# Decoder block: latent attention, context-driven mixing and routed top-two experts

A Trainium2 kernel in raw Bass, and a series of changes to it. Each change is traced through the code, then its result is given.

The kernel runs in raw Bass: each engine follows its own program, and counting semaphores alone order one engine against another. Attention walks 64 head-and-batch units in eight laps; each lap but the last folds the next head pair's weights into `m_sb` and `n_sb`, the latter double-buffered by slot, and the output tiles multiply `mixT` by `n_sb` and are added into `resid`. A mixing phase then builds token-mixing weights from the context, normalises again, transposes each row tile through `bank[4]` into `xT4`, and computes router logits into `bank[5]`. The last phase ranks tokens, scatters them by expert, and runs routed and shared experts. The `latents`, `late` and `last` tensor groups are stacked over the same SBUF bytes, so each tensor also depends on the last use of what lay beneath it.

## The inputs

The reference program's inputs, by name, type and shape:

~~~text
x: float32 [4, 512, 512]
ctx_1024: float32 [4, 512, 256]
L0_attn_W_DKV_w: float32 [128, 512]
L0_attn_W_DKV_b: float32 [128]
L0_attn_W_UK_w: float32 [2048, 128]
L0_attn_W_UK_b: float32 [2048]
L0_attn_W_UV_w: float32 [2048, 128]
L0_attn_W_UV_b: float32 [2048]
L0_attn_W_KR_w: float32 [64, 128]
L0_attn_W_KR_b: float32 [64]
L0_attn_W_DQ_w: float32 [384, 512]
L0_attn_W_DQ_b: float32 [384]
L0_attn_W_UQ_w: float32 [2048, 384]
L0_attn_W_UQ_b: float32 [2048]
L0_attn_W_QR_w: float32 [64, 128]
L0_attn_W_QR_b: float32 [64]
L0_attn_W_O_w: float32 [512, 2048]
L0_attn_W_O_b: float32 [512]
L0_xattn_Wq: float32 [128, 256]
L0_xattn_bq: float32 [128]
L0_xattn_Wk: float32 [128, 256]
L0_xattn_bk: float32 [128]
L0_ffn_router_w: float32 [8, 512]
L0_ffn_wg: float32 [8, 512, 352]
L0_ffn_wu: float32 [8, 512, 352]
L0_ffn_wd: float32 [8, 352, 512]
L0_ffn_sg: float32 [512, 704]
L0_ffn_su: float32 [512, 704]
L0_ffn_sd: float32 [704, 512]
~~~

## The kernel

This version passes the check below. Parts that the changes do not touch are left out, as marked.

~~~python
from contextlib import ExitStack
import concourse.bass as bass
from concourse import mybir
from concourse.alu_op_type import AluOpType as ALU
ACT = mybir.ActivationFunctionType
AX = mybir.AxisListType
F32 = mybir.dt.float32
F32R = mybir.dt.float32r
U32 = mybir.dt.uint32
I32 = mybir.dt.int32
P = 128
B, S, D = 4, 512, 512
QT = S // P
TT = B * QT
KD = D // P
H, DH = 16, 128
KVC, QC = 128, 384
KQ = QC // P
C = 256
KC = C // P
E, EH, NSH = 8, 352, 2
NE = E + NSH
KH = 3
HW = [128, 128, EH - 256]
EW = KD * 2 * EH + KH * D
LEAST = 2
SLOT_TILES = 2 * TT + E * LEAST
LN_EPS = 1e-5
GATE_EPS = 1e-20
SCALE = float(DH) ** -0.5
PACK = QC + KVC + KVC + D
O_UQ, O_UK, O_UV, O_WO = 0, QC, QC + KVC, QC + 2 * KVC
UNITS = H * B
LAP = 2 * B
LAPS = UNITS // LAP
FILL = -(-SLOT_TILES // (LAPS - 1))
FOLDS = {3: ("N", 0), 4: ("M", 0), 5: ("M", 1), 6: ("N", 1)}
def decoder_kernel(nc, x, proj_w, proj_b, heads_w, uq_b, uv_b, o_b, ctx_t, qk_w, qk_b,
# ... lines 39 to 41 left out
    sorted_dram = nc.dram_tensor("sorted_rows", [(LAPS - 1) * FILL * P, D], F32, kind="Internal").ap()
    routed_dram = sorted_dram
    with ExitStack() as life:
        def sb(name, shape, dt=F32, stack=life):
            return stack.enter_context(nc.sbuf_tensor(name, shape, dt))
        def sem(name):
            return life.enter_context(nc.semaphore(name))
        resid = sb("resid", [P, TT, D])
        ident = sb("ident", [P, P])
        zero_rows = sb("zero_rows", [P, D])
        stats = sb("stats", [P, 2, QT, 6])
        moments = sb("moments", [P, 2, QT, 2])
        rstd = sb("rstd", [P, 2, QT])
        vareps = sb("vareps", [P, 2, QT])
        neg_half = sb("neg_half", [P, QT])
        routw = sb("routw", [P, KD, E])
        negmax = sb("negmax", [P, 8])
        rowsum = sb("rowsum", [P, 8])
        rowinv = sb("rowinv", [P, 8])
        latents = ExitStack()
        ckvT = sb("ckvT", [P, 2, B * S], F32R, latents)
        ckv = sb("ckv", [P, B, 2, QT, KVC], F32R, latents)
        n_sb = sb("n_sb", [P, 2, 2, 2, D], F32R, latents)
        cqT = sb("cqT", [P, 2, KQ, B * S], F32R, latents)
        pack = sb("pack", [P, PACK], F32, latents)
        m_sb = sb("m_sb", [P, 2, 2, QC], F32R, latents)
        qb_now = sb("qb_now", [P, 2], F32, latents)
        uqb = sb("uqb", [P, H], F32, latents)
        uvb = sb("uvb", [P, H], F32, latents)
        ob_cols = sb("ob_cols", [P, KD], F32, latents)
        ob_wide = pack[:, 0:KD * P]
        ob_row = pack[:, KD * P:KD * P + D]
        early = ExitStack()
        projw_raw = sb("projw_raw", [P, KD, D], F32, early)
        projw = sb("projw", [P, 2, KD, D], F32R, early)
        projb = sb("projb", [P, 1 + KQ], F32, early)
        xnT1 = sb("xnT1", [P, 2, 2, KD, S], F32R, early)
        xn1 = sb("xn1", [P, QT, D], F32, early)
        early.close()
        mid = ExitStack()
        qT = sb("qT", [P, 2, 2, S], F32R, mid)
        probs = sb("probs", [P, QT, S], F32, mid)
        pT = sb("pT", [P, 2, 2, QT, S], F32R, mid)
        mixT = sb("mixT", [P, 2, 2, 2, S], F32R, mid)
        mid.close()
        latents.close()
        late = ExitStack()
        xn4 = sb("xn4", [P, TT, D], F32, late)
        xT4 = sb("xT4", [P, QT, KD, P], F32, late)
        xn3 = sb("xn3", [P, QT, D], F32, late)
        ctx_raw = sb("ctx_raw", [P, 2, KC, S], F32, late)
        ctxT = sb("ctxT", [P, 2, KC, S], F32R, late)
        qkw_raw = sb("qkw_raw", [P, KC, 2 * P], F32, late)
        qkw = sb("qkw", [P, 2, KC, 2 * P], F32R, late)
        qkb = sb("qkb", [P, 2], F32, late)
        qk3 = sb("qk3", [P, 2, 2, S], F32R, late)
        probs3 = sb("probs3", [P, QT, S], F32, late)
        pT3 = sb("pT3", [P, 2, 2, QT, S], F32R, late)
        xnT3 = sb("xnT3", [P, 2, 2, KD, S], F32R, late)
        late.close()
        last = ExitStack()
        last.enter_context(nc.sbuf_tensor("xn4_kept", [P, TT, D], F32))
        rows = sb("rows", [P, D], F32, last)
        silu_g = sb("silu_g", [P, EH], F32, last)
        hid = sb("hid", [P, EH], F32, last)
        y_out = sb("y_out", [P, D], F32, last)
        xT = sb("xT", [P, 2, KD, P], F32R, last)
        (logit, gate, pick, pick0, pick1, expert_no, tile_floor, rank, sum_a,
         sum_b) = (sb(f"grid{i}", [P, TT, E], F32, last) for i in range(10))
        ew_raw = sb("ew_raw", [P, EW], F32, last)
        ew = sb("ew", [P, 2, 2, EW], F32R, last)
        hidT = sb("hidT", [P, 2, KH, P], F32R, last)
        picked = sb("picked", [P, 2, 2, D], F32, last)
        grid_i = sb("grid_i", [P, 2, TT, E], I32, last)
        top = sb("top", [P, TT, 8], F32, last)
        topi = sb("topi", [P, TT, 8], U32, last)
        topf = sb("topf", [P, TT, 8], F32, last)
        col16 = sb("col16", [P, TT], F32, last)
        col16b = sb("col16b", [P, TT], F32, last)
        tiles_of = sb("tiles_of", [P, E], F32, last)
        ends_a = sb("ends_a", [P, E], F32, last)
        ends_b = sb("ends_b", [P, E], F32, last)
        first_f = sb("first_f", [P, E + 1], F32, last)
        first_i = sb("first_i", [P, E + 1], I32, last)
        base = sb("base", [P, E], F32, last)
        choice_gate = sb("choice_gate", [P, 2, TT], F32, last)
        choice_slot = sb("choice_slot", [P, 2, TT], F32, last)
        choice_row = sb("choice_row", [P, 2, TT], U32, last)
        tri = sb("tri", [P, P], F32, last)
        ones4 = sb("ones4", [P, P], F32, last)
        last.close()
        bank = [life.enter_context(nc.psum_tensor(f"bank{i}", [P, D], F32)) for i in range(8)]
        def trio(stage):
            return sem(f"{stage}_product"), sem(f"{stage}_high"), sem(f"{stage}_split")
        projw_loaded = sem("projw_loaded")
        bias_loaded = sem("bias_loaded")
        x_loaded = [sem(f"x_loaded{b}") for b in range(B)]
        ident_zero = sem("ident_zero")
        ident_ready = sem("ident_ready")
        var_ready = sem("var_ready")
        rstd_ready = sem("rstd_ready")
        vec_step = sem("vec_step")
        pack_loaded = sem("pack_loaded")
        fold_product, fold_high, fold_split = trio("fold")
        projw_high = sem("projw_high")
        projw_split = sem("projw_split")
        norm1_ready = sem("norm1_ready")
        proj_product, proj_high, proj_split = trio("proj")
        ob_spread = sem("ob_spread")
        ob_product = sem("ob_product")
        ob_ready = sem("ob_ready")
        obias_added = sem("obias_added")
        turned = sem("turned")
        turned_high = sem("turned_high")
        turned_low = sem("turned_low")
        att_product, att_high, att_split = trio("att")
        scores_ready = sem("scores_ready")
        negmax_ready = sem("negmax_ready")
        exp_done = sem("exp_done")
        rowinv_ready = sem("rowinv_ready")
        probs_begun = sem("probs_begun")
        probs_ready = sem("probs_ready")
        out_ready = sem("out_ready")
        out_added = sem("out_added")
        mixw_loaded = sem("mixw_loaded")
        ctx_loaded = [sem("ctx_loaded0"), sem("ctx_loaded1")]
        mixw_high = sem("mixw_high")
        ctx_high = sem("ctx_high")
        ctx_split = sem("ctx_split")
        norm3_ready = sem("norm3_ready")
        mix_product, mix_high, mix_split = trio("mix")
        scores3_ready = sem("scores3_ready")
# ... lines 174 to 180 left out
        rows4_turned = sem("rows4_turned")
        rows4_taken = sem("rows4_taken")
        norm4_ready = sem("norm4_ready")
        logits_ready = sem("logits_ready")
        gate_shift = sem("gate_shift")
        gate_exp = sem("gate_exp")
# ... lines 187 to 210 left out
        def mm3(pe, acc, lhs, rhs, first, final):
            pe.matmul(acc, lhs[1], rhs[0], start=first, stop=False)
            pe.matmul(acc, lhs[0], rhs[1], start=False, stop=False)
            return pe.matmul(acc, lhs[0], rhs[0], start=False, stop=final)
        def both(t, *index):
            return t[(slice(None), 0) + index], t[(slice(None), 1) + index]
        def f32(ap):
            return ap.bitcast(F32)
        ALL = slice(None)
# ... lines 220 to 228 left out
        PER_LAP = LAP * (QT + 2) + len(FOLDS)
        assert splits["T", 2 * LAP, 0] - splits["T", LAP, 0] == PER_LAP
        def split_no(kind, unit, s, lap):
            return splits[kind, unit, s] + PER_LAP * lap
        def has(unit):
            return 0 <= unit < UNITS
        def fold_of(u):
            return FOLDS.get(u % LAP) if 0 <= u < UNITS - LAP else None
        def outs_of(u, s):
            if s % 2 == 0 or u < 3:
                return None
            bb, i = ((u - 3) // 2, s // 2) if u % 2 else ((u - 4) // 2, 2 + s // 2)
            return (bb, i) if 0 <= bb < UNITS // 2 else None
# ... lines 242 to 334 left out
        def none(*_):
            pass
        mix_no = {}
        def count_mix(kind):
            return lambda *step: mix_no.update({(kind,) + step: len(mix_no) + 1})
        mixing(none, lambda b: [count_mix("project")(b, i) for i in range(2)], none, none, count_mix("turn"), none, none,
               none, count_mix("rows3"), none, none, none, none, none)
        def split_bank(n):
            return bank[2 + n % 2]
# ... lines 344 to 351 left out
        def hold(eng, s, value):
            if not isinstance(value, int) or value > 0:
                eng.wait_ge(s, value)
        def first_unit(eng, e):
            least = LEAST * e if isinstance(e, int) else LEAST
            return TT + eng.value_load(first_i[0:1, bass.ds(e, 1)], min_val=least, max_val=SLOT_TILES)
# ... lines 358 to 362 left out
            def expert(e, before):
                start, stop = first_unit(eng, e), first_unit(eng, e + 1)
                unit(start, (e + 1) % 2, e % 2, "routed", None, before, TT - 1, opens=e + 1)
                with eng.Fori(start + 1, stop) as n:
                    unit(n, (e + 1) % 2, (e + 1) % 2, "routed", None, "routed", None)
# ... lines 368 to 377 left out
        @block.sync
        def _(sp):
            def load_x(b):
                sp.dma_start(resid[:, QT * b:QT * (b + 1), :], xv[:, QT * b:QT * (b + 1), :]).then_inc(x_loaded[b], 16)
            def load_head(h):
                sp.dma_start(pack[:], heads_w[h]).then_inc(pack_loaded, 16)
            load_x(0)
            for dst, src in ((projb, proj_b), (uqb, uq_b), (uvb, uv_b), (ob_cols, o_b)):
                sp.dma_start(dst[:], src).then_inc(bias_loaded, 16)
            load_head(0)
            for b in range(1, B):
                load_x(b)
            sp.wait_ge(fold_product, 2)
            load_head(1)
            sp.wait_ge(fold_product, 4)
            load_head(2)
            sp.wait_ge(zero_ready, 1)
            def lap(pair, another=True):
                sp.wait_ge(att_product, splits["F", 4, 0] + PER_LAP * (pair - 1))
                load_head(2 * pair + 1)
                with sp.Fori((pair - 1) * FILL, (pair - 1) * FILL + FILL) as i:
                    sp.dma_start(sorted_dram[bass.ds(i * P, P), :], zero_rows[:]).then_inc(zeroed, 16)
                if another:
                    sp.wait_ge(att_product, splits["F", 6, 0] + PER_LAP * (pair - 1))
                    load_head(2 * pair + 2)
            with sp.Fori(1, LAPS - 1) as pair:
                lap(pair)
            lap(LAPS - 1, another=False)
            sp.wait_ge(att_product, splits["Q", UNITS - 1, 0])
            sp.dma_start(qkw_raw[:], qk_w).then_inc(mixw_loaded, 16)
            sp.dma_start(qkb[:], qk_b).then_inc(mixw_loaded, 16)
            sp.dma_start(routw[:], router_w).then_inc(rout_loaded, 16)
            for b in range(B):
                if b >= 2:
                    sp.wait_ge(ctx_split, b - 1)
                sp.dma_start(ctx_raw[:, b % 2, :, :], ctx_t[:, :, b * S:(b + 1) * S]).then_inc(ctx_loaded[b % 2], 16)
            def load_rows(n, src):
                hold(sp, x_product, n)
                sp.dma_start(rows[:], src).then_inc(rows_loaded, 16)
            def sorted_rows(n):
                return sorted_dram[bass.ds((n - TT) * P, P), :]
            sp.wait_ge(norm4_ready, TT)
            sp.wait_ge(logits_ready, TT)
            load_rows(0, xn4[:, 0, :])
            with sp.Fori(1, TT) as n:
                load_rows(n, xn4[:, bass.ds(n, 1), :].rearrange("p o d -> p (o d)"))
            sp.wait_ge(slots_ready, 1)
            sp.wait_ge(scattered, 16 * 2 * TT)
            stop = first_unit(sp, E)
            load_rows(TT, sorted_dram[0:P, :])
            with sp.Fori(TT + 1, stop) as n:
                load_rows(n, sorted_rows(n))
            load_rows(stop, xn4[:, 0, :])
            with sp.Fori(1, TT) as t:
                load_rows(stop + t, xn4[:, bass.ds(t, 1), :].rearrange("p o d -> p (o d)"))
            sp.wait_ge(stored, 16 * TT)
        @block.gpsimd
        def _(pool):
            norms = [0]
            def inverse_std(which=0):
                norms[0] += 1
                pool.wait_ge(var_ready, norms[0])
                pool.tensor_tensor(rstd[:, which], vareps[:, which], neg_half[:], ALU.pow).then_inc(rstd_ready, 1)
            pool.memset(zero_rows[:], 0.0).then_inc(zero_ready, 1)
            pool.memset(neg_half[:], -0.5)
            pool.memset(ident[:], 0.0).then_inc(ident_zero, 1)
            pool.wait_ge(ident_zero, 1)
            pool.affine_select(out=ident[:], in_=ident[:], compare_op=ALU.not_equal, fill=1.0, base=0,
                               pattern=[[-1, P]], channel_multiplier=1).then_inc(ident_ready, 1)
            for b in range(B):
                inverse_std()
            def iteration(u, lap):
                for s in range(QT):
                    if has(u + 1):
                        n = QT * (u + 1) + s
                        pool.wait_ge(rowinv_ready, n + 1 + lap * (QT * LAP))
                        pool.sem_inc(probs_begun, 1)
                        pool.tensor_scalar(probs[:, s, :], probs[:, s, :], rowinv[:, n % 8:n % 8 + 1], None,
                                           ALU.mult).then_inc(probs_ready, 1)
                    if outs_of(u, s) and outs_of(u, s)[0] >= (LAPS - 1) * B and u >= UNITS - LAP:
                        bb, i = outs_of(u, s)
                        t = QT * (bb % B) + i
                        pool.wait_ge(ob_ready, 1)
                        pool.wait_ge(out_added, QT * bb + i + 1)
                        pool.tensor_tensor(resid[:, t, :], resid[:, t, :], ob_row, ALU.add).then_inc(obias_added, 1)
            laps(pool, iteration)
            def ctx_low(b):
                pool.wait_ge(ctx_high, b + 1)
                pool.tensor_tensor(ctxT[:, 1, :, :], ctx_raw[:, b % 2, :, :], f32(ctxT[:, 0, :, :]),
                                   ALU.subtract).then_inc(ctx_split, 1)
            def probs_tile(b, s):
                n = QT * b + s
                pool.wait_ge(rowinv3_ready, n + 1)
                pool.tensor_scalar(probs3[:, s, :], probs3[:, s, :], rowinv[:, n % 8:n % 8 + 1], None,
                                   ALU.mult).then_inc(probs3_ready, 1)
            def var4_pool(b):
                inverse_std(1)
                if b == B - 2:
                    pool.wait_ge(mixed_added, TT - QT)
                    load_expert(0)
            def load_expert(pos):
                hold(pool, ew_split, pos)
                pool.dma_start(ew_raw[:, 0:KD * 2 * EH], gate_up_w[pos]).then_inc(ew_loaded, 16)
                for k in range(KH):
                    o = KD * 2 * EH + k * D
                    pool.dma_start(ew_raw[0:HW[k], o:o + D], down_w[pos, k * P:k * P + HW[k], :]).then_inc(ew_loaded, 16)
# ... lines 484 to 493 left out
            pool.iota(grid_i[:, 1], pattern=[[P, TT], [0, E]], base=0, channel_multiplier=0)
            pool.memset(ones4[:], 1.0).then_inc(grids_ready, 1)
            pool.wait_ge(grids_ready, 1)
            pool.affine_select(out=tri[:], in_=ones4[:], compare_op=ALU.is_gt, fill=0.0, base=0,
                               pattern=[[1, P]], channel_multiplier=-1).then_inc(grids_ready, 1)
            expert_low(0)
# ... lines 500 to 514 left out
            def store_out(t):
                pool.wait_ge(combined, t + 1)
                pool.dma_start(ov[:, t, :], resid[:, t, :]).then_inc(stored, 16)
# ... lines 518 to 527 left out
        def _(act):
            def copy(dst, src, scale=1.0):
                return act.activation(dst, src, ACT.Copy, scale=scale)
            def fold_high_part(kind, j, slot, src):
                if kind == "M":
                    return copy(m_sb[:, 0, j, :], src[:, 0:QC], SCALE)
                return copy(n_sb[:, slot, 0, j, :], src[:])
            act.dma_start(projw_raw[:], proj_w).then_inc(projw_loaded, 16)
            act.wait_ge(projw_loaded, 16)
            copy(projw[:, 0, :, :], projw_raw[:]).then_inc(projw_high, 1)
            def rows_high(b, t):
                act.wait_ge(proj_product, proj_no["rows", b, t])
                copy(xnT1[:, b % 2, 0, :, t * P:(t + 1) * P],
                     bank[t % 2][:].rearrange("p (k c) -> p k c", k=KD)).then_inc(proj_high, 1)
            def latent_high(b, m):
                cols = slice(b * S, (b + 1) * S)
                act.wait_ge(proj_product, proj_no["latent", b, m])
                dst = ckvT[:, 0, cols] if m == 0 else cqT[:, 0, m - 1, cols]
                act.activation(dst, bank[2 + m][:], ACT.Identity, bias=projb[:, m:m + 1]).then_inc(proj_high, 1)
            def turned_part(b):
                act.wait_ge(turned, 2 * b + 1)
                copy(ckv[:, b, 0, :, :], bank[6][:].rearrange("p (k c) -> p k c", k=QT)).then_inc(turned_high, 1)
            def fold_first(j):
                for i, kind in enumerate("MN"):
                    act.wait_ge(fold_product, 2 * j + i + 1)
                    fold_high_part(kind, j, 0, bank[6 + i]).then_inc(fold_high, 1)
            act.wait_ge(bias_loaded, 16 * 4)
            projections(rows_high, latent_high, turned_part, fold_first)
            def iteration(u, lap):
                tiles = lap * (QT * LAP)
                for s in range(QT):
                    if has(u):
                        act.wait_ge(att_product, split_no("T", u, s, lap))
                        copy(pT[:, u % 2, 0, :, s * P:(s + 1) * P],
                             bank[2 + s % 2][:].rearrange("p (k c) -> p k c", k=QT)).then_inc(att_high, 1)
                    if has(u + 1):
# ... lines 564 to 572 left out
                    if s == 3 and fold_of(u):
                        kind, j = fold_of(u)
                        act.wait_ge(att_product, split_no("F", u, 0, lap))
                        fold_high_part(kind, j, (u // LAP + lap + 1) % 2, bank[4]).then_inc(att_high, 1)
                    if s == 3 and has(u - 1):
                        v = u - 1
                        act.wait_ge(att_product, split_no("V", v, 0, lap))
                        copy(mixT[:, v // 2 % 2, v % 2, 0, :], bank[5][:]).then_inc(att_high, 1)
            act.wait_ge(proj_split, B * (QT + 1 + KQ))
            laps(act, iteration)
            def expert_high(pos):
                act.wait_ge(ew_loaded, 64 * pos + 64)
                for rws, c0, c1 in ((P, 0, EW - D), (HW[2], EW - D, EW)):
                    copy(ew[0:rws, pos % 2, 0, c0:c1], ew_raw[0:rws, c0:c1]).then_inc(ew_high, 1)
            act.wait_ge(mixw_loaded, 32)
            copy(qkw[:, 0, :, :], qkw_raw[:]).then_inc(mixw_high, 1)
            def high(dst, n, bias=None, k=KD):
                act.wait_ge(mix_product, n)
                src = split_bank(n)[:]
                if bias is None:
                    copy(dst, src.rearrange("p (k c) -> p k c", k=k)).then_inc(mix_high, 1)
                else:
                    act.activation(dst, src, ACT.Identity, bias=bias).then_inc(mix_high, 1)
            def ctx_part(b):
                act.wait_ge(ctx_loaded[b % 2], 16 * (b // 2 + 1))
                if b:
                    act.wait_ge(mix_product, mix_no["project", b - 1, 1])
                copy(ctxT[:, 0, :, :], ctx_raw[:, b % 2, :, :]).then_inc(ctx_high, 1)
            def project_part(b):
                for i in range(2):
                    high(qk3[:, i, 0, :], mix_no["project", b, i], qkb[:, i:i + 1])
            def exp_tile(b, s):
                n = QT * b + s
                act.wait_ge(negmax3_ready, n + 1)
                act.activation(probs3[:, s, :], bank[s % 2][:], ACT.Exp, bias=negmax[:, n % 8:n % 8 + 1],
                               accum_out=rowsum[:, n % 8:n % 8 + 1]).then_inc(exp3_done, 1)
            def turn_part(b, s):
                high(pT3[:, b % 2, 0, :, s * P:(s + 1) * P], mix_no["turn", b, s], k=QT)
            def rows3_part(b, s):
                high(xnT3[:, b % 2, 0, :, s * P:(s + 1) * P], mix_no["rows3", b, s])
            def rows4_part(b, s):
                act.wait_ge(rows4_turned, QT * b + s + 1)
                copy(xT4[:, s], bank[4][:].rearrange("p (k c) -> p k c", k=KD)).then_inc(rows4_taken, 1)
            def mix_part(b, s):
                if (b, s) == (B - 1, 2):
                    expert_high(0)
            mixing(ctx_part, project_part, exp_tile, none, turn_part, none, none, none, rows3_part, mix_part, none, none,
                   none, rows4_part)
            act.wait_ge(gate_shift, 1)
            act.activation(gate[:], gate[:], ACT.Exp).then_inc(gate_exp, 1)
            def x_part(n):
                act.wait_ge(x_product, n + 1)
                copy(xT[:, 0], bank[4][:].rearrange("p (k c) -> p k c", k=KD)).then_inc(x_high, 1)
            def silu(n):
                act.wait_ge(gu_ready, n + 1)
                act.activation(silu_g[:], bank[0][:, 0:EH], ACT.Silu).then_inc(silu_done, 1)
            def hid_part(n):
                act.wait_ge(hidT_product, n + 1)
                for k, rws in ((slice(0, 2), P), (slice(2, 3), HW[2])):
                    copy(hidT[0:rws, 0, k, :],
                         bank[2][0:rws, k.start * P:k.stop * P].rearrange("p (k c) -> p k c", c=P)).then_inc(hidT_high, 1)
            def take_routed(n):
                act.wait_ge(y_ready, n + 1)
                act.wait_ge(routed_stored, (n - TT + 1) * 16)
                copy(y_out[:], bank[3][:]).then_inc(y_taken, 1)
                act.wait_ge(y_taken, n + 1)
                act.dma_start(routed_dram[bass.ds((n - TT) * P, P), :], y_out[:]).then_inc(routed_stored, 16)
            def begin():
                x_part(0)
                silu(0)
                x_part(1)
                expert_high(1)
            def unit(n, slot, last_slot, stage, tile, last_stage, last_tile, opens=None, more=True):
                hid_part(n - 1)
                silu(n)
                if more:
                    x_part(n + 1)
                if last_stage == "routed":
                    take_routed(n - 1)
                if opens is not None and not (isinstance(opens, int) and opens == NE - 1):
                    if last_stage != "routed":
                        act.wait_ge(y_ready, n)
                    expert_high(opens + 1)
            def end(n):
                hid_part(n - 1)
# ... lines 658 to 660 left out
        def _(dve):
            step, norms = [0], [0]
            def own(op):
                step[0] += 1
                op.then_inc(vec_step, 1)
                return step[0]
            def row_stats(b, s, which=0):
                return dve.bn_stats(stats[:, which, s, :], resid[:, QT * b + s, :])
# ... lines 669 to 675 left out
            def center(xn, b, s, norm, which=0):
                dve.wait_ge(rstd_ready, norm)
                return dve.tensor_scalar(xn, resid[:, QT * b + s, :], moments[:, which, s, 0:1], rstd[:, which, s:s + 1],
                                         ALU.subtract, ALU.mult)
# ... lines 680 to 687 left out
            def low(dst, src, hi, scale=1.0):
                return dve.scalar_tensor_tensor(dst, src, scale, f32(hi), ALU.mult, ALU.subtract)
            def low_bias(dst, src, bias, hi):
                return dve.scalar_tensor_tensor(dst, src, bias, f32(hi), ALU.add, ALU.subtract)
# ... lines 692 to 704 left out
            def latent_low(b, m):
                cols = slice(b * S, (b + 1) * S)
                dve.wait_ge(proj_high, proj_no["latent", b, m])
                hi, lo = (ckvT[:, i, cols] if m == 0 else cqT[:, i, m - 1, cols] for i in range(2))
                low_bias(lo, bank[2 + m][:], projb[:, m:m + 1], hi).then_inc(proj_split, 1)
            def turned_part(b):
                dve.wait_ge(turned, 2 * b + 2)
                dve.tensor_copy(ckv[:, b, 1, :, :], bank[7][:].rearrange("p (k c) -> p k c", k=QT)).then_inc(turned_low, 1)
            def fold_first(j):
                for i, kind in enumerate("MN"):
                    dve.wait_ge(fold_high, 2 * j + i + 1)
                    fold_low_part(kind, j, j, 0, bank[6 + i]).then_inc(fold_split, 1)
# ... lines 717 to 722 left out
            def invert(n, lap):
                dve.wait_ge(exp_done, n + 1 + lap * (QT * LAP))
                dve.reciprocal(rowinv[:, n % 8:n % 8 + 1], rowsum[:, n % 8:n % 8 + 1]).then_inc(rowinv_ready, 1)
# ... lines 726 to 775 left out
            def project_low(b):
                for i in range(2):
                    split(qk3[:, i, 1, :], qk3[:, i, 0, :], mix_no["project", b, i], qkb[:, i:i + 1])
            def score_max(b, s):
                n = QT * b + s
                dve.wait_ge(scores3_ready, n + 1)
                dve.tensor_reduce(negmax[:, n % 8:n % 8 + 1], bank[s % 2][:], AX.X, ALU.max,
                                  negate=True).then_inc(negmax3_ready, 1)
            def invert3(b, s):
                n = QT * b + s
                dve.wait_ge(exp3_done, n + 1)
                dve.reciprocal(rowinv[:, n % 8:n % 8 + 1], rowsum[:, n % 8:n % 8 + 1]).then_inc(rowinv3_ready, 1)
            def part_low(t, b, s, n, k=KD):
                part = (slice(None), slice(s * P, (s + 1) * P))
                split(t[(ALL, b % 2, 1) + part], t[(ALL, b % 2, 0) + part], n, k=k)
            def turn_low(b, s):
                part_low(pT3, b, s, mix_no["turn", b, s], QT)
            def rows3_low(b, s):
                part_low(xnT3, b, s, mix_no["rows3", b, s])
            def stats3(b, s):
                dve.wait_ge(obias_added, QT * b + s + 1)
                stats_step["3", b] = own(row_stats(b, s))
            def var3(b):
                dve.wait_ge(vec_step, stats_step["3", b])
                norm_of["3", b] = variance()
            def center3(b, s):
                if b:
                    dve.wait_ge(mix_product, mix_no["rows3", b - 1, s])
                center(xn3[:, s, :], b, s, norm_of["3", b]).then_inc(norm3_ready, 1)
# ... lines 805 to 810 left out
            def var4(b):
                dve.wait_ge(vec_step, stats_step["4", b])
                norm_of["4", b] = variance(1)
            def center4(b, s):
                center(xn4[:, QT * b + s, :], b, s, norm_of["4", b], 1).then_inc(norm4_ready, 1)
            mixing(none, project_low, score_max, invert3, turn_low, stats3, var3, center3, rows3_low, none, add, var4,
                   center4, none)
            def wide(col):
                return col.unsqueeze(2).to_broadcast([P, TT, E])
            def across(row):
                return row.unsqueeze(1).to_broadcast([P, TT, E])
            def then(op):
                dve.wait_ge(vec_step, own(op))
            dve.wait_ge(grids_ready, 2)
            then(dve.tensor_copy(expert_no[:], grid_i[:, 0]))
            then(dve.tensor_copy(tile_floor[:], grid_i[:, 1]))
            dve.wait_ge(logits_ready, TT)
            then(dve.tensor_copy(logit[:], bank[5][:, 0:TT * E].rearrange("p (t e) -> p t e", e=E)))
            then(dve.tensor_reduce(col16[:], logit[:], AX.X, ALU.max))
            dve.tensor_tensor(gate[:], logit[:], wide(col16[:]), ALU.subtract).then_inc(gate_shift, 1)
            dve.wait_ge(gate_exp, 1)
            then(dve.tensor_reduce(col16[:], gate[:], AX.X, ALU.add))
            then(dve.reciprocal(col16b[:], col16[:]))
            then(dve.tensor_tensor(gate[:], gate[:], wide(col16b[:]), ALU.mult))
            for t in range(TT):
                n = own(dve.max(top[:, t, :], gate[:, t, :]))
            dve.wait_ge(vec_step, n)
            for t in range(TT):
                n = own(dve.max_index(topi[:, t, :], top[:, t, :], gate[:, t, :]))
            dve.wait_ge(vec_step, n)
            then(dve.tensor_copy(topf[:], topi[:]))
            dve.tensor_tensor(pick0[:], expert_no[:], wide(topf[:, :, 0]), ALU.is_equal)
            then(dve.tensor_tensor(pick1[:], expert_no[:], wide(topf[:, :, 1]), ALU.is_equal))
            dve.tensor_tensor(pick[:], pick0[:], pick1[:], ALU.add).then_inc(picks_ready, 1)
            dve.wait_ge(picks_ready, 1)
            then(dve.tensor_tensor(gate[:], gate[:], pick[:], ALU.mult))
            then(dve.tensor_reduce(col16[:], gate[:], AX.X, ALU.add))
            then(dve.tensor_scalar(col16[:], col16[:], GATE_EPS, None, ALU.add))
            then(dve.reciprocal(col16b[:], col16[:]))
            then(dve.tensor_tensor(gate[:], gate[:], wide(col16b[:]), ALU.mult))
            dve.wait_ge(ranks_ready, 1)
            counts = bank[5][:, TT * E:2 * TT * E].rearrange("p (t e) -> p t e", e=E)
            dve.tensor_copy(rank[:], bank[5][:, 0:TT * E].rearrange("p (t e) -> p t e", e=E))
            then(dve.tensor_copy(sum_a[:], counts))
            def running(a, b, shape, size):
                d = 1
# ... lines 857 to 861 left out
                return a, b
            total, spare = running(sum_a, sum_b, None, TT)
            tokens_of = total[:, TT - 1, :]
            then(dve.tensor_tensor(spare[:], across(tokens_of), tile_floor[:], ALU.is_gt))
            then(dve.tensor_reduce(tiles_of[:], spare[:].rearrange("p t e -> p e t"), AX.X, ALU.add))
            then(dve.tensor_scalar(ends_a[:], tiles_of[:], float(LEAST), None, ALU.max))
# ... lines 868 to 873 left out
            then(dve.tensor_scalar(base[:], base[:], float(P), None, ALU.mult))
            then(dve.tensor_tensor(rank[:], rank[:], total[:], ALU.add))
            then(dve.tensor_tensor(rank[:], rank[:], counts, ALU.subtract))
            then(dve.tensor_tensor(rank[:], rank[:], across(base[:]), ALU.add))
            for c, chosen in enumerate((pick0, pick1)):
                then(dve.tensor_tensor(spare[:], chosen[:], gate[:], ALU.mult))
                then(dve.tensor_reduce(choice_gate[:, c, :], spare[:], AX.X, ALU.add))
                then(dve.tensor_tensor(spare[:], chosen[:], rank[:], ALU.mult))
                then(dve.tensor_reduce(choice_slot[:, c, :], spare[:], AX.X, ALU.add))
            dve.tensor_copy(choice_row[:], choice_slot[:]).then_inc(slots_ready, 1)
            def x_low(n):
                dve.wait_ge(x_high, n + 1)
                low(xT[:, 1], bank[4][:].rearrange("p (k c) -> p k c", k=KD), xT[:, 0]).then_inc(x_split, 1)
            def hidden(n):
                dve.wait_ge(silu_done, n + 1)
                dve.tensor_tensor(hid[:], silu_g[:], bank[1][:, 0:EH], ALU.mult).then_inc(hid_ready, 1)
            def hid_low(n):
                dve.wait_ge(hidT_high, 2 * n + 2)
                for k, rws in ((slice(0, 2), P), (slice(2, 3), HW[2])):
                    low(hidT[0:rws, 1, k, :], bank[2][0:rws, k.start * P:k.stop * P].rearrange("p (k c) -> p k c", c=P),
                        hidT[0:rws, 0, k, :]).then_inc(hidT_split, 1)
# ... lines 895 to 907 left out
            def begin():
                x_low(0)
                hidden(0)
                x_low(1)
# ... lines 912 to 918 left out
            def end(n):
                hid_low(n - 1)
                take(n - 1, TT - 1, "combined")
            units(dve, begin, unit, end)
        @block.tensor
        def _(pe):
# ... lines 925 to 1046 left out
            def begin_split(n):
                hold(pe, mix_split, n - 2)
                return split_bank(n)
            def project3(b):
                pe.wait_ge(ctx_split, b + 1)
                for i in range(2):
                    acc = begin_split(mix_no["project", b, i])
                    for k in range(KC):
                        op = mm3(pe, acc[:], both(qkw, k, slice(i * P, (i + 1) * P)), both(ctxT, k, ALL),
                                 k == 0, k == KC - 1)
                    op.then_inc(mix_product, 1)
            def scores3(b, s):
                n = QT * b + s
                if s == 0:
                    pe.wait_ge(mix_split, mix_no["project", b, 1])
                hold(pe, exp3_done, n - 1)
                mm3(pe, bank[s % 2][:], both(qk3[:, 0], slice(s * P, (s + 1) * P)), both(qk3[:, 1], ALL), True, True).then_inc(scores3_ready, 1)
            def rows3(b, s):
                pe.wait_ge(norm3_ready, QT * b + s + 1)
                acc = begin_split(mix_no["rows3", b, s])
                for k in range(KD):
                    op = pe.transpose(acc[:, k * P:(k + 1) * P], xn3[:, s, k * P:(k + 1) * P], ident[:])
                op.then_inc(mix_product, 1)
            def turn3(b, s):
                pe.wait_ge(probs3_ready, QT * b + s + 1)
                acc = begin_split(mix_no["turn", b, s])
                for k in range(QT):
                    op = pe.transpose(acc[:, k * P:(k + 1) * P], probs3[:, s, k * P:(k + 1) * P], ident[:])
                op.then_inc(mix_product, 1)
            def mix3(b, s):
                t = QT * b + s
                if s == 0:
                    pe.wait_ge(mix_split, max(mix_no["turn", b, QT - 1], mix_no["rows3", b, QT - 1]))
                hold(pe, mixed_added, t - 1)
                for k in range(QT):
                    op = mm3(pe, bank[6 + t % 2][:], both(xnT3[:, b % 2], k, slice(s * P, (s + 1) * P)),
                             both(pT3[:, b % 2], k, ALL), k == 0, k == QT - 1)
                op.then_inc(mixed_ready, 1)
            def logits(b, s):
                t = QT * b + s
                pe.wait_ge(rows4_taken, t + 1)
                for k in range(KD):
                    op = pe.matmul(bank[5][:, t * E:(t + 1) * E], xT4[:, s, k], routw[:, k],
                                   start=k == 0, stop=k == KD - 1)
                op.then_inc(logits_ready, 1)
            def rows4(b, s):
                t = QT * b + s
                pe.wait_ge(norm4_ready, t + 1)
                hold(pe, rows4_taken, t)
                for k in range(KD):
                    op = pe.transpose(bank[4][:, k * P:(k + 1) * P], xn4[:, t, k * P:(k + 1) * P], ident[:])
                op.then_inc(rows4_turned, 1)
                if t:
                    logits((t - 1) // QT, (t - 1) % QT)
            mixing(none, project3, scores3, none, turn3, none, none, none, rows3, mix3, none, none, none, rows4)
            logits(B - 1, QT - 1)
            pe.wait_ge(gate_shift, 1)
            def turn_rows(n):
                pe.wait_ge(rows_loaded, 16 * n + 16)
                hold(pe, x_split, n)
                for k in range(KD):
                    op = pe.transpose(bank[4][:, k * P:(k + 1) * P], rows[:, k * P:(k + 1) * P], ident[:])
                op.then_inc(x_product, 1)
            def gate_up(n, slot):
                pe.wait_ge(x_split, n + 1)
                for half in range(2):
                    for k in range(KD):
                        o = k * 2 * EH + half * EH
                        op = mm3(pe, bank[half][:, 0:EH], both(xT, k, ALL), (ew[:, slot, 0, o:o + EH], ew[:, slot, 1, o:o + EH]),
                                 k == 0, k == KD - 1)
                op.then_inc(gu_ready, 1)
            def turn_hid(n):
                pe.wait_ge(hid_ready, n + 1)
                hold(pe, hidT_split, 2 * n)
                for k in range(KH):
                    op = pe.transpose(bank[2][0:HW[k], k * P:(k + 1) * P], hid[:, k * P:k * P + HW[k]], ident[:])
                op.then_inc(hidT_product, 1)
            def down(n, slot):
                pe.wait_ge(hidT_split, 2 * n + 2)
                hold(pe, y_taken, n)
                for k in range(KH):
                    o = KD * 2 * EH + k * D
                    rws = HW[k]
                    op = mm3(pe, bank[3][:], (hidT[0:rws, 0, k, :], hidT[0:rws, 1, k, :]),
                             (ew[0:rws, slot, 0, o:o + D], ew[0:rws, slot, 1, o:o + D]), k == 0, k == KH - 1)
                op.then_inc(y_ready, 1)
            def begin():
                turn_rows(0)
                pe.wait_ge(ew_split, 1)
                gate_up(0, 0)
                turn_rows(1)
# ... lines 1138 to 1145 left out
            def end(n):
                turn_hid(n - 1)
                down(n - 1, (NE - 1) % 2)
            pe.wait_ge(picks_ready, 1)
            pe.wait_ge(grids_ready, 2)
            pe.matmul(bank[5][:, 0:TT * E], tri[:], pick[:].rearrange("p t e -> p (t e)"), start=True, stop=True)
            pe.matmul(bank[5][:, TT * E:2 * TT * E], ones4[:], pick[:].rearrange("p t e -> p (t e)"), start=True,
                      stop=True).then_inc(ranks_ready, 1)
            units(pe, begin, unit, end)
def kernel(**inputs):
# ... lines 1156 to 1161 left out
    def tiles(w):
        return w.reshape(-1, P, w.shape[1]).transpose(1, 0, 2)
    def columns(v):
        return v.reshape(-1, P).T
# ... lines 1166 to 1186 left out
    args = [nc.dram_tensor(k, v.shape, mybir.dt.from_np(v.dtype), kind="ExternalInput").ap() for k, v in data.items()]
    out = nc.dram_tensor("out", [B * S, D], F32, kind="ExternalOutput").ap()
# ... lines 1189 to 1192 left out
~~~

## The check

Each version is built for the chip and then run in the instruction-level simulator with its race detector on. The run must end, and the outputs must be finite and agree with the reference within bounds. A version can fail by a data race (a PSUM bank conflict among them), a semaphore race, a deadlock, NaN or inf, wrong values, a read of memory that it has not written, or a refusal by the build. The simulator fills memory that was never written with NaN and refuses most reads of bytes that still belong to an earlier tile.

## Change 1, to the kernel above

~~~diff
--- before.py
+++ after.py
@@ -87,7 +87,7 @@
         latents.close()
         late = ExitStack()
         xn4 = sb("xn4", [P, TT, D], F32, late)
-        xT4 = sb("xT4", [P, QT, KD, P], F32, late)
+        xT4 = sb("xT4", [P, 2, KD, P], F32, late)
         xn3 = sb("xn3", [P, QT, D], F32, late)
         ctx_raw = sb("ctx_raw", [P, 2, KC, S], F32, late)
         ctxT = sb("ctxT", [P, 2, KC, S], F32R, late)
@@ -105,14 +105,16 @@
         silu_g = sb("silu_g", [P, EH], F32, last)
         hid = sb("hid", [P, EH], F32, last)
         y_out = sb("y_out", [P, D], F32, last)
+        tri = sb("tri", [P, P], F32, last)
+        ones4 = sb("ones4", [P, P], F32, last)
         xT = sb("xT", [P, 2, KD, P], F32R, last)
-        (logit, gate, pick, pick0, pick1, expert_no, tile_floor, rank, sum_a,
-         sum_b) = (sb(f"grid{i}", [P, TT, E], F32, last) for i in range(10))
         ew_raw = sb("ew_raw", [P, EW], F32, last)
         ew = sb("ew", [P, 2, 2, EW], F32R, last)
         hidT = sb("hidT", [P, 2, KH, P], F32R, last)
         picked = sb("picked", [P, 2, 2, D], F32, last)
         grid_i = sb("grid_i", [P, 2, TT, E], I32, last)
+        (logit, gate, pick, pick0, pick1, expert_no, tile_floor, rank, sum_a,
+         sum_b) = (sb(f"grid{i}", [P, TT, E], F32, last) for i in range(10))
         top = sb("top", [P, TT, 8], F32, last)
         topi = sb("topi", [P, TT, 8], U32, last)
         topf = sb("topf", [P, TT, 8], F32, last)
@@ -127,8 +129,6 @@
         choice_gate = sb("choice_gate", [P, 2, TT], F32, last)
         choice_slot = sb("choice_slot", [P, 2, TT], F32, last)
         choice_row = sb("choice_row", [P, 2, TT], U32, last)
-        tri = sb("tri", [P, P], F32, last)
-        ones4 = sb("ones4", [P, P], F32, last)
         last.close()
         bank = [life.enter_context(nc.psum_tensor(f"bank{i}", [P, D], F32)) for i in range(8)]
         def trio(stage):
@@ -612,7 +612,7 @@
                 high(xnT3[:, b % 2, 0, :, s * P:(s + 1) * P], mix_no["rows3", b, s])
             def rows4_part(b, s):
                 act.wait_ge(rows4_turned, QT * b + s + 1)
-                copy(xT4[:, s], bank[4][:].rearrange("p (k c) -> p k c", k=KD)).then_inc(rows4_taken, 1)
+                copy(xT4[:, s % 2], bank[4][:].rearrange("p (k c) -> p k c", k=KD)).then_inc(rows4_taken, 1)
             def mix_part(b, s):
                 if (b, s) == (B - 1, 2):
                     expert_high(0)
@@ -1086,7 +1086,7 @@
                 t = QT * b + s
                 pe.wait_ge(rows4_taken, t + 1)
                 for k in range(KD):
-                    op = pe.matmul(bank[5][:, t * E:(t + 1) * E], xT4[:, s, k], routw[:, k],
+                    op = pe.matmul(bank[5][:, t * E:(t + 1) * E], xT4[:, t % 2, k], routw[:, k],
                                    start=k == 0, stop=k == KD - 1)
                 op.then_inc(logits_ready, 1)
             def rows4(b, s):
~~~

The change cuts xT4 to two slots, indexed by s % 2 and t % 2, and reorders the last group so that tri and ones4 precede xT and the grids follow grid_i. Two things are to be checked: whether each rows4_part copy into xT4 comes after the logits that read that slot, and whether the bytes ew_raw and ew now take have had their last late-group use when written.

On PE, `rows4` for tile t issues transposes that raise `rows4_turned` to t + 1, then calls `logits` for tile t - 1. So `logits` of tile t - 2 precedes tile t's transposes, and the Trainium skill's TensorE page has matmuls complete in program order. `rows4_part` waits for t + 1, so its slot is free. For the second place, xT4 loses 1,024 elements per partition; ahead of `ew_raw`, 256 come in and 1,280 go out. Both groups slide equally, so `ew_raw` and `ew` keep the same late tensors beneath them.

`ctx_raw` slides too. `late` begins where `latents` began, where `n_sb` spans elements 8192 to 12288. `ctx_raw` now starts at 8192 + 1024 + 2048 = 11264, so its buffer 0 covers the low part of n_sb slot 1, the last lap's N weights. SP waits only for `splits["Q", UNITS - 1, 0]`. Unit 63's V product comes later, and so do output tiles of the last lap, pair 31's at u = 65 and 66 by `outs_of` among them, which read that slot. The load is not ordered after those reads.

Verdict: it fails with a data race.

Result: the version failed with a data race.

~~~text
RaceCondition: Single-core race (core 0)
WRITE(ctx_raw) without proper synchronization with prior op READ(n_sb) which is PE instruction #4196, but this WRITE is only synchronized with PE instructions through #4181. The current op is SDMA packets on HWDGE queue of SP (qSPDynamicHW) engines 0,1,2,3,4,5,6,7,8,9,10,11,12,13,14,15 (#76 on engine 0).
Prior Instruction I-6783 :  PE Matmult out=[dt.float32@bank7_set:[[512, 128], [1, 512]]] in=[dt.float32r@n_sb_set+3072:[[4096, 128], [1, 512]], dt.float32r@mixT_set+2176:[[4096, 128], [1, 128]]] start_tensor_calc=False stop_tensor_calc=False tile_size=(128, 128) tile_position=(0, 0) 
[cut]
~~~

## Change 2, to the kernel above

~~~diff
--- before.py
+++ after.py
@@ -612,7 +612,7 @@
                 high(xnT3[:, b % 2, 0, :, s * P:(s + 1) * P], mix_no["rows3", b, s])
             def rows4_part(b, s):
                 act.wait_ge(rows4_turned, QT * b + s + 1)
-                copy(xT4[:, s], bank[4][:].rearrange("p (k c) -> p k c", k=KD)).then_inc(rows4_taken, 1)
+                copy(xT4[:, s % 2], bank[4][:].rearrange("p (k c) -> p k c", k=KD)).then_inc(rows4_taken, 1)
             def mix_part(b, s):
                 if (b, s) == (B - 1, 2):
                     expert_high(0)
@@ -1086,7 +1086,7 @@
                 t = QT * b + s
                 pe.wait_ge(rows4_taken, t + 1)
                 for k in range(KD):
-                    op = pe.matmul(bank[5][:, t * E:(t + 1) * E], xT4[:, s, k], routw[:, k],
+                    op = pe.matmul(bank[5][:, t * E:(t + 1) * E], xT4[:, t % 2, k], routw[:, k],
                                    start=k == 0, stop=k == KD - 1)
                 op.then_inc(logits_ready, 1)
             def rows4(b, s):
~~~

The change makes rows4_part and logits use only two of the four slots of xT4, chosen by s % 2 and t % 2, and leaves its allocation as it was. Two things are to be checked: whether the wait on rows4_turned puts each copy into xT4 after the logits of two tiles earlier, and whether s % 2 and t % 2 name the same slot for every tile.

On PE, `rows4` for tile t transposes into `bank[4]`, attaches `op.then_inc(rows4_turned, 1)` to the last transpose, and only then calls `logits` for tile t - 1. The issue order is therefore `logits` of t - 2, transposes of t, `logits` of t - 1. The Trainium skill's TensorE page states that a transpose is a matmul and that matmuls complete in program order. `rows4_part` waits for `rows4_turned` at t + 1, so when ACT copies tile t, tile t - 2 has been read. Tile t - 1 lies in the other slot. In turn, `logits` waits for `rows4_taken` at t + 1 before it reads.

The copy uses s % 2 and the matmul t % 2, with `t = QT * b + s` and QT = 4. Since 4b is even, the two agree for all 16 tiles. Slot 0 lies under `rows`, which SP loads after `sp.wait_ge(logits_ready, TT)`. Slot 1 lies under `silu_g` and part of `hid`, whose writers stand behind `gate_shift` and the DVE's own wait on `logits_ready`.

Verdict: it passes the check.

Result: the version passed the check.

## Change 3, to the kernel above

~~~diff
--- before.py
+++ after.py
@@ -105,6 +105,8 @@
         silu_g = sb("silu_g", [P, EH], F32, last)
         hid = sb("hid", [P, EH], F32, last)
         y_out = sb("y_out", [P, D], F32, last)
+        tri = sb("tri", [P, P], F32, last)
+        ones4 = sb("ones4", [P, P], F32, last)
         xT = sb("xT", [P, 2, KD, P], F32R, last)
         (logit, gate, pick, pick0, pick1, expert_no, tile_floor, rank, sum_a,
          sum_b) = (sb(f"grid{i}", [P, TT, E], F32, last) for i in range(10))
@@ -127,8 +129,6 @@
         choice_gate = sb("choice_gate", [P, 2, TT], F32, last)
         choice_slot = sb("choice_slot", [P, 2, TT], F32, last)
         choice_row = sb("choice_row", [P, 2, TT], U32, last)
-        tri = sb("tri", [P, P], F32, last)
-        ones4 = sb("ones4", [P, P], F32, last)
         last.close()
         bank = [life.enter_context(nc.psum_tensor(f"bank{i}", [P, D], F32)) for i in range(8)]
         def trio(stage):
@@ -417,7 +417,6 @@
             def sorted_rows(n):
                 return sorted_dram[bass.ds((n - TT) * P, P), :]
             sp.wait_ge(norm4_ready, TT)
-            sp.wait_ge(logits_ready, TT)
             load_rows(0, xn4[:, 0, :])
             with sp.Fori(1, TT) as n:
                 load_rows(n, xn4[:, bass.ds(n, 1), :].rearrange("p o d -> p (o d)"))
~~~

The change moves tri and ones4 to just before xT in the last group and drops the sync engine's wait on logits_ready ahead of load_rows(0). Two things are to be checked: whether the gpsimd writes of ones4 and tri come after the last use of the bytes they now take, and whether norm4_ready alone puts the load into rows after every logits read of the xT4 bytes beneath it.

xn4 fills elements 0 to 8192 of the shared region, so xT4 spans 8192 to 10240 and its slot 3 starts at 9728. `rows`, `silu_g`, `hid` and `y_out` end at 9920; `tri` takes 9920 to 10048 and `ones4` 10048 to 10176, both inside slot 3. The pool fills `ones4` after its last `inverse_std`, with no wait on the memset. PE takes in the copy of tile 11 through `rows4_taken` at 12, first in `rows4` of tile 12. That step waits for `norm4_ready` at 13, whose `center4` waits for the pool's last rstd. The pool's waits therefore precede that knowledge, and the memset is unordered against the copy of tile 11 into slot 3 and PE's `logits` read of it, which follows in the same step.

`rows` covers slot 0. `norm4_ready` at 16 reports only DVE's `center4`, while `logits` of tile 12 is issued on PE inside `rows4` of tile 13. That is a second fault. The memset is met first: it follows the pool's rstd and iota work, whereas the load needs four `center4` passes after that same rstd.

Verdict: it fails with a data race.

Result: the version failed with a data race.

~~~text
RaceCondition: Single-core race (core 0)
WRITE(ones4) without proper synchronization with prior op WRITE(xT4) which is Activation instruction #785, but this WRITE is only synchronized with Activation instructions through #781.
Prior Instruction I-1966 : ACT Activation wait:S[rows4_turned]>=12 out=[dt.float32@xT4_set+1536:[[2048, 128], [1, 512]]] in=[dt.float32@bank4_set:[[512, 128], [1, 512]], 0, 1, 0] func=ActivationFunctionType.Copy  update:S[rows4_taken]++1
Current Instruction I-704 :  PL Memset out=[dt.float32@ones4_set:[[128, 128], [1, 128]]] mode=Const constant=1065353216  update:S[grids_ready]++1
~~~
